# A change to a kernel

A Trainium2 kernel in Tile for eight cores. Each change is traced through the code before it is run; then its result is given, and at the end why.

## The inputs

From the reference program:

~~~python
kernel_name = 'mk_adaln_attn_ffn_d1_seqx_r4_553b1d'
~~~

The reference program's inputs, by name, type and shape, before any split over the cores:

~~~text
x: bfloat16 [8, 512, 256]
cond_1024: bfloat16 [8, 256]
L0_cond_Wx: bfloat16 [256, 256]
L0_cond_Wh: bfloat16 [256, 256]
L0_cond_b: bfloat16 [256]
L0_attn_A_log: bfloat16 [64]
L0_attn_D: bfloat16 [256]
L0_attn_C_re: bfloat16 [256, 64]
L0_attn_C_im: bfloat16 [256, 64]
L0_attn_log_dt: bfloat16 [256]
L0_cond2_W_f: bfloat16 [256, 256]
L0_cond2_b_f: bfloat16 [256]
L0_cond2_W_i: bfloat16 [256, 256]
L0_cond2_b_i: bfloat16 [256]
L0_cond2_W_h: bfloat16 [256, 256]
L0_cond2_b_h: bfloat16 [256]
L0_ffn_router_w: bfloat16 [256, 16]
L0_ffn_router_b: bfloat16 [16]
L0_ffn_w_gate: bfloat16 [16, 256, 352]
L0_ffn_w_up: bfloat16 [16, 256, 352]
L0_ffn_w_down: bfloat16 [16, 352, 256]
L0_ffn_sw_gate: bfloat16 [256, 352]
L0_ffn_sw_up: bfloat16 [256, 352]
L0_ffn_sw_down: bfloat16 [352, 256]
~~~

## The kernel

This version passes the check below. Parts that the changes do not touch are left out, as marked.

~~~python
import ml_dtypes
import numpy as np
import concourse.bass as bass
import concourse.tile as tile
from concourse import mybir
from concourse.kernels.custom_comms.mesh import tile_mesh_allgather_device
from concourse.replica_groups import get_cc_xor_peer_info
F32, F16, BF = mybir.dt.float32, mybir.dt.float16, mybir.dt.bfloat16
U32, U16, I32 = mybir.dt.uint32, mybir.dt.uint16, mybir.dt.int32
AF = mybir.ActivationFunctionType
OP = mybir.AluOpType
AX = mybir.AxisListType
SYNC = mybir.DependencyInfo(mybir.DependencyClass.Sync, mybir.DependencyReason.DATA)
NOSYNC = mybir.DependencyInfo(mybir.DependencyClass.NoSync, mybir.DependencyReason.SCHED_ONLY)
GROUPS = [list(range(8))]
ALL = ("core_a", "core_b", "hbm")
WARM = 18
NSEG = 64
E = 16
NT = 23
CAP = 640.0
TOL = 2.0 ** -8
NFIX = 16
OOB = 2000.0
def input_shard_spec():
    return {
        "x": (ALL, None, None),
        "cond_1024": (ALL, None),
        "L0_attn_C_re": (ALL, None),
        "L0_attn_log_dt": (ALL,),
    }
def _tables():
    p = np.arange(128)
    base = 8 * (p % 64) + p // 64
    kk = np.arange(512)
    fwd = np.zeros((128, 4, 1024), np.float16)
    for g in range(4):
        t = base + 2 * g
        ang = np.pi * ((t[:, None] * (2 * kk[None, :] + 1)) % 2048) / 1024.0
        fwd[:, g, :512] = np.cos(ang)
        fwd[:, g, 512:] = np.sin(ang)
    l = np.arange(512)
    inv = np.zeros((128, 8, 512), np.float16)
    for q in range(4):
# ... lines 45 to 47 left out
        inv[:, 4 + q, :] = np.sin(ang)
    return fwd, inv, base.astype(np.float32)
def kernel(tc, ins, outs):
    nc = tc.nc
    V, S, P, G, D = nc.vector, nc.scalar, nc.tensor, nc.gpsimd, nc.sync
# ... lines 53 to 69 left out
    mask_d = nc.inline_tensor(np.tile(lower, (1, 128)), name="lowmask")
    xin, out = ins["x"], outs[0]
    pid = nc.sync.partition_id()
    with tc.sbuf_pool(name="sb", bufs=1) as sb, tc.sbuf_pool(name="wk", bufs=2) as wk, \
            tc.psum_pool(name="ps", bufs=1) as ps:
        turns = []
        def pt(tag, shape=(128, 512), dt=F32, name=None):
            if tag == "u":
                tag = "bk"[len(turns) % 2]
                turns.append(tag)
            return ps.tile(list(shape), dt, tag=tag, bufs=2, name=name or "ps_" + tag)
        x_t = sb.tile([128, 4, 256], BF, name="x_t")
        D.dma_start(out=x_t[:], in_=xin[0].rearrange("(i p) d -> p i d", p=128))
        eyeb = sb.tile([128, 128], BF, name="eyeb")
        S.dma_start(out=eyeb[:], in_=eyeb_d[:, :])
        Wx = sb.tile([128, 2, 256], BF, name="Wx")
        D.dma_start(out=Wx[:], in_=ins["L0_cond_Wx"].rearrange("(k p) h -> p k h", p=128))
        Wh = sb.tile([128, 2, 256], BF, name="Wh")
        S.dma_start(out=Wh[:], in_=ins["L0_cond_Wh"].rearrange("(k p) h -> p k h", p=128))
        brow = sb.tile([128, 256], BF, name="brow")
        G.memset(brow[:], 0.0)
        row0 = sb.tile([2, 128], BF, name="row0")
        D.dma_start(out=row0[:], in_=ins["cond_1024"][0].rearrange("(k p) -> k p", p=128))
        G.dma_start(out=brow[0:1, :], in_=ins["L0_cond_b"].rearrange("(o d) -> o d", o=1))
        dtb = sb.tile([128, 16], BF, name="dtb")
        alb = sb.tile([128, 1], BF, name="alb")
        for h in range(2):
            D.dma_start(out=alb[64 * h:64 * h + 64, :], in_=ins["L0_attn_A_log"].rearrange("(n o) -> n o", o=1))
            D.dma_start(out=dtb[64 * h:64 * h + 64, :],
                        in_=ins["L0_attn_log_dt"][16 * h:16 * h + 16].rearrange("(o m) -> o m", o=1).to_broadcast([64, 16]))
        rows = sb.tile([8, 128], BF, name="rows")
        for i, n in enumerate(["L0_attn_D", "L0_cond2_b_f", "L0_cond2_b_i", "L0_cond2_b_h"]):
            G.dma_start(out=rows[2 * i:2 * i + 2, :], in_=ins[n].rearrange("(k p) -> k p", p=128))
        cst = sb.tile([128, 441], F32, name="cst")
        D.dma_start(out=cst[:], in_=cst_d[:, :])
        C16 = sb.tile([16, 2, 64], BF, name="C16")
        G.dma_start(out=C16[:], in_=ins["L0_attn_C_re"].rearrange("(h m) n -> m h n", h=2))
        fwd = sb.tile([128, 4, 1024], F16, name="fwd")
        D.dma_start(out=fwd[:], in_=fwd_d[:, :, :])
        gw_n = {}
        for n in ("W_f", "W_i", "W_h"):
            gw_n[n] = sb.tile([128, 2, 256], BF, name="n" + n)
            D.dma_start(out=gw_n[n][:], in_=ins["L0_cond2_" + n].rearrange("(k p) d -> p k d", p=128))
        inv = sb.tile([128, 8, 512], F16, name="inv", tag="inv")
        D.dma_start(out=inv[:], in_=inv_d[:, :, :])
        lmask = sb.tile([128, 8], F32, name="lmask")
        D.dma_start(out=lmask[:], in_=mask_d[bass.ds(pid, 1), :].rearrange("o (p r) -> (o p) r", p=128))
        rw = sb.tile([128, 2, E], BF, name="rw")
        D.dma_start(out=rw[:], in_=ins["L0_ffn_router_w"].rearrange("(k p) e -> p k e", p=128))
        rbp = sb.tile([128, E], BF, name="rbp")
        G.memset(rbp[:], 0.0)
        D.dma_start(out=rbp[0:1, :], in_=ins["L0_ffn_router_b"].rearrange("(o e) -> o e", o=1))
        wg = sb.tile([128, E + 1, 2, 352], BF, name="wg")
        wu = sb.tile([128, E + 1, 2, 352], BF, name="wu")
        wd = sb.tile([128, E + 1, 3, 256], BF, name="wd")
# ... lines 125 to 127 left out
        D.dma_start(out=wd[:, E, 0:2, :], in_=ins["L0_ffn_sw_down"][0:256].rearrange("(k p) f -> p k f", p=128))
        D.dma_start(out=wd[0:96, E, 2, :], in_=ins["L0_ffn_sw_down"][256:352])
# ... lines 130 to 135 left out
        ones_s = sb.tile([128, 128], BF, name="ones_s")
        V.memset(ones_s[:], 1.0)
        ones4 = sb.tile([128, 256], BF, name="ones4")
        V.memset(ones4[:], 1.0)
        zero = sb.tile([128, 512], F32, name="zero")
        G.memset(zero[:], 0.0)
        rw32 = sb.tile([128, 2, E], F32, name="rw32")
        G.tensor_copy(out=rw32[:], in_=rw[:])
        epsb = sb.tile([128, 1], F32, name="epsb")
        V.memset(epsb[:], 1e-8)
        xP = sb.tile([128, 2, 8, NSEG + 3], BF, name="xP")
# ... lines 147 to 157 left out
        h0v = sb.tile([128, 2], F32, name="h0v")
        vec = sb.tile([128, 8], F32, name="vec")
        Dv, bfv, biv, bhv = (vec[:, 2 * i:2 * i + 2] for i in range(4))
        eyeh = sb.tile([128, 128], F16, name="eyeh")
        V.tensor_copy(out=eyeh[:], in_=eyeb[:])
        hA = [sb.tile([128, 2, 2, 32], F16, name=f"hs{i}") for i in range(2)]
        uT = sb.tile([128, 2, 8, NSEG], F16, name="uT")
        latest = {}
        def seq(engine, inst):
            if engine in latest:
                tc.add_manual_dep(inst.ins, latest[engine].ins.name, NOSYNC, reason="in the order written")
            latest[engine] = inst
            return inst
        def mm(*args, **kw):
            return seq("PE", P.matmul(*args, skip_group_check=True, **kw))
        def turn_pe(*args):
            return seq("PE", P.transpose(*args))
        def act(**kw):
            return seq("ACT", S.activation(**kw))
        u4 = sb.tile([128, 4, 256], F16, name="u4")
        todo = []
        def fft_turn(U, g):
            pu = pt("a", (128, 256), F16, "pu")
            for h in range(2):
                turn_pe(pu[:, 128 * h:128 * h + 128],
                        uT[:, h, 2 * g:2 * g + 2, :].rearrange("p s k -> p (s k)"), eyeh[:])
            V.tensor_copy(out=u4[:, g, :], in_=pu[:])
            todo.extend((U, g, q) for q in (0, 4, 1, 5, 2, 6, 3, 7))
        def fft_queue(n):
            for U, g, q in todo[:n]:
                mm(U[q % 4][:, q // 4, :], lhsT=fwd[:, g, 128 * q:128 * q + 128], rhs=u4[:, g, :],
                   start=(g == 0 and q < 4), stop=(g == 3))
            del todo[:n]
        trib = sb.tile([128, 128], BF, name="trib")
        V.tensor_copy(out=trib[:], in_=cst[:, c_tri:c_tri + 128])
        i128 = sb.tile([128, 128], BF, name="i128")
        V.tensor_copy(out=i128[:], in_=cst[:, c_row:c_row + 128])
        alpha = sb.tile([128, 1], F32, name="alpha")
        dts = sb.tile([128, 16], F32, name="dts")
        nad = sb.tile([128, 16], F32, name="nad")
        arg2 = sb.tile([128, 16, 2, 4], F32, name="arg2")
        E2r = sb.tile([128, 16, 2, 4], F32, name="E2r")
        E2 = sb.tile([128, 16, 2, 2, 4], F16, name="E2")
        V.memset(E2[:], 0.0)
        E1 = sb.tile([128, 16, 2, 64], F16, name="E1", tag="e4")
        Kt = sb.tile([128, 4, 32], F16, name="Kt")
        Kmy = sb.tile([128, 256], F16, name="Kmy")
        Kall = sb.tile([128, 8, 256], F16, name="Kall")
        gwT = {}
        diagD = sb.tile([128, 2, 128], BF, name="diagD")
        def k_scales():
            pv = pt("k", (128, 8), BF, "pv")
            turn_pe(pv[:], rows[:], eyeb[0:8, 0:8])
            V.tensor_copy(out=vec[:], in_=pv[:])
            pc = pt("k", (128, 16), BF, "pc")
            turn_pe(pc[:], C16[:].rearrange("m h n -> m (h n)"), eyeb[0:16, 0:16])
            act(out=alpha[:], in_=alb[:], func=AF.Exp)
            act(out=dts[:], in_=dtb[:], func=AF.Exp)
            V.tensor_scalar(out=nad[:], in0=dts[:], scalar1=alpha[:], scalar2=-1.0, op0=OP.mult, op1=OP.mult)
            V.tensor_tensor(out=arg2[:].rearrange("p m s g -> p m (s g)"), in0=nad[:].unsqueeze(2).to_broadcast([128, 16, 8]),
                            in1=cst[:, c_g2:c_g2 + 8].unsqueeze(1).to_broadcast([128, 16, 8]), op=OP.mult)
            return pc
        def k_phases(pc):
            act(out=E2r[:], in_=arg2[:], func=AF.Exp)
            for h in range(2):
                half = slice(64 * h, 64 * h + 64)
                V.tensor_tensor(out=E2[half, :, h].rearrange("p m s g -> p m (s g)"), in0=E2r[half].rearrange("p m s g -> p m (s g)"),
                                in1=pc[half].unsqueeze(2).to_broadcast([64, 16, 8]), op=OP.mult)
        def k_rates(c):
            arg1 = wk.tile([128, 2, 64], F32, name="arg1", bufs=3)
            V.tensor_tensor(out=arg1[:], in0=nad[:, 2 * c:2 * c + 2].unsqueeze(2).to_broadcast([128, 2, 64]),
                            in1=cst[:, c_base:c_base + 64].unsqueeze(1).to_broadcast([128, 2, 64]), op=OP.mult)
            act(out=E1[:, 2 * c:2 * c + 2, 0, :], in_=arg1[:], func=AF.Exp)
            V.tensor_copy(out=E1[:, 2 * c:2 * c + 2, 1, :], in_=E1[:, 2 * c:2 * c + 2, 0, :])
        kps = {}
        def k_times(part):
            if part == 0:
                kps["pk"] = pt("k", (128, 16, 2, 2, 4), F32, "pk")
            pk = kps["pk"]
            for m in range(4 * part, 4 * part + 4):
                mm(pk[:, m].rearrange("p h s g -> p (h s g)"), lhsT=E1[:, m].rearrange("p s k -> p (s k)"),
                   rhs=E2[:, m].rearrange("p h s g -> p (h s g)"), start=(m == 0), stop=(m == 15))
            if part == 3:
                for s2 in range(2):
                    half = slice(64 * s2, 64 * s2 + 64)
                    for h in range(2):
                        V.tensor_copy(out=Kt[half, :, 16 * h:16 * h + 16].rearrange("p g m -> p m g"), in_=pk[half, :, h, s2, :])
        def k_spectrum(part):
            if part == 0:
                kps["pkf"] = pt("k", (128, 8, 32), F32, "pkf")
            pkf = kps["pkf"]
            for q in (part,):
                for g in range(4):
                    mm(pkf[:, q, :], lhsT=fwd[:, g, 128 * q:128 * q + 128], rhs=Kt[:, g, :],
                       start=(q == 0 and g == 0), stop=(g == 3))
            if part == 7:
                V.tensor_scalar(out=Kmy[:], in0=pkf[:].rearrange("p q m -> p (q m)"), scalar1=1.0 / 512.0, scalar2=None, op0=OP.mult)
                tile_mesh_allgather_device(tc, Kall[:], Kmy[:], "R p f -> S p R f", replica_groups=GROUPS)
        def gate_weights(n):
            gwT[n] = sb.tile([128, 2, 256], BF, name="T" + n)
            pw = pt("a", (128, 2, 256), BF, "pw")
            for k in range(2):
                for h in range(2):
                    turn_pe(pw[:, k, 128 * h:128 * h + 128], gw_n[n][:, h, 128 * k:128 * k + 128], eyeb[:])
            V.tensor_copy(out=gwT[n][:], in_=pw[:])
        xw = [pt("t", (128, 8, 2, 32), F32, f"xw{i}") for i in range(2)]
        def x_part(i, part):
            m, k = part // 3, part % 3
            if k < 2:
                mm(xw[i][:, :, m, :], lhsT=Wx[:, k, 128 * m:128 * m + 128], rhs=xT[:, k, :, 32 * i:32 * i + 32],
                   start=(part == 0), stop=False)
            else:
                mm(xw[i][:, :, m, :], lhsT=brow[:, 128 * m:128 * m + 128], rhs=ones4[:].rearrange("p (s k) -> p s k", k=32),
                   start=False, stop=False)
        between = {2 * j: [] for j in range(WARM + 9)}
        between.update({2 * j + 1: [] for j in range(WARM + 9)})
        def at(j, i, f, *args):
            between[2 * j + i].append(lambda: f(*args))
        def scales():
            kps["pc"] = k_scales()
# ... lines 278 to 288 left out
        U = []
        def start_fft():
            U.extend(pt("u", (128, 2, 256), F32, f"U{i}") for i in range(4))
# ... lines 292 to 300 left out
        def fill(i, j, m):
            if m == 0:
                pr[i, j // 2] = pt("ab"[i], (128, 2, 2, 32), F32, "pr")
            o = pr[i, j // 2][:, :, m, :]
            c = 3 + (j - WARM) // 8 + 32 * i
            s = (j - WARM) % 8
            for k in range(2):
                mm(o, lhsT=Wx[:, k, 128 * m:128 * m + 128], rhs=xP[:, k, s:s + 2, c:c + 32], start=(m == 0 and k == 0), stop=False)
            mm(o, lhsT=brow[:, 128 * m:128 * m + 128], rhs=ones_s[:, 0:64].rearrange("p (s k) -> p s k", s=2), start=False, stop=False)
        guess = sb.tile([128, 2, NSEG], F16, name="guess")
# ... lines 311 to 315 left out
        for j in range(WARM + 8):
# ... lines 317 to 321 left out
            for i in range(2):
                c0 = a if i == 0 else 0
                pre = pr[i, j // 2][:, j % 2] if j < WARM else xw[i][:, d]
                if prev is not None:
                    for k in range(2):
                        for m in range(2):
                            mm(pre[:, m, c0:], lhsT=Wh[:, k, 128 * m:128 * m + 128], rhs=prev[:, i, k, c0:],
                               start=False, stop=(k == 1))
                act(out=nxt[:, i, :, c0:], in_=pre[:, :, c0:], func=AF.Tanh)
                if j >= WARM:
                    V.tensor_copy(out=uT[:, :, d, 32 * i:32 * i + 32], in_=nxt[:, i])
                if j // 2 * 2 + 2 < WARM:
                    fill(i, j // 2 * 2 + 2, j % 2)
                if i == 1 and j == 0:
# ... lines 336 to 338 left out
                    for t in hA:
                        V.tensor_copy(out=t[:, 0, :, 0:3], in_=h0v[:].unsqueeze(2).to_broadcast([128, 2, 3]))
                for f in between[2 * j + i]:
                    f()
# ... lines 343 to 346 left out
        for h in range(2):
            V.tensor_scalar(out=diagD[:, h, :], in0=eyeb[:], scalar1=Dv[:, h:h + 1], scalar2=None, op0=OP.mult)
        gap = sb.tile([128, 2, NSEG - 1], F32, name="gap")
        G.tensor_tensor(out=gap[:], in0=guess[:, :, 1:NSEG], in1=uT[:, :, 7, 0:NSEG - 1], op=OP.subtract)
        G.tensor_tensor(out=gap[:], in0=gap[:], in1=gap[:], op=OP.mult)
        worst = sb.tile([128, 1], F32, name="worst")
        V.reduce_max(out=worst[:], in_=gap[:].rearrange("p m k -> p (m k)"), axis=AX.X)
        bad = sb.tile([128, 1], BF, name="bad")
        V.tensor_scalar(out=bad[:], in0=worst[:], scalar1=TOL * TOL, scalar2=None, op0=OP.is_gt)
        pbad = pt("t", (1, 1), F32, "pbad")
        P.matmul(pbad[:], lhsT=bad[:], rhs=ones_s[:, 0:1], start=True, stop=True)
        nbad = sb.tile([1, 1], I32, name="nbad")
        V.tensor_copy(out=nbad[:], in_=pbad[:])
        apart = nc.values_load(nbad[:], min_val=0, max_val=128,
                               skip_runtime_bounds_check_because="a count of at most 128 partitions")
        Us = sb.tile([128, 4, 2, 256], F16, name="Us", tag="e4")
        Y = sb.tile([128, 2, 4, 256], F16, name="Y")
        x1 = sb.tile([128, 2, 512], F16, name="x1")
        dummy = sb.tile([1, 4], F32, name="dummy")
        def conv(U, preload):
            if preload:
                S.activation(out=dummy[:, 0:1], in_=uT[0:1, 0, 7, 63:64], func=AF.Sigmoid)
            x1p = [pt("a", (128, 512), F32, "x1p") for h in range(2)]
            for h in range(2):
                P.matmul(x1p[h][:], lhsT=eyeb[:], rhs=xT[:, h].rearrange("p s k -> p k s"), start=True, stop=False)
                P.matmul(x1p[h][:], lhsT=diagD[:, h, :], rhs=uT[:, h].rearrange("p s k -> p k s"), start=False, stop=False)
            for i in range(4):
                S.activation(out=Us[:, i], in_=U[i][:], func=AF.Copy)
                uu = Us[:, i].rearrange("p c (r m) -> p c r m", m=32)
                kc, ks = (Kall[:, :, 32 * q:32 * q + 32].unsqueeze(1).to_broadcast([128, 2, 8, 32]) for q in (i, 4 + i))
                tA = wk.tile([128, 2, 256], F16, name="tA")
                tB = wk.tile([128, 2, 256], F16, name="tB")
                V.tensor_tensor(out=tA[:].rearrange("p c (r m) -> p c r m", m=32), in0=uu, in1=kc, op=OP.mult)
                (G if i % 2 == 1 else V).tensor_tensor(out=tB[:].rearrange("p c (r m) -> p c r m", m=32), in0=uu, in1=ks, op=OP.mult)
                V.tensor_tensor(out=Y[:, 0, i], in0=tA[:, 0], in1=tB[:, 1], op=OP.subtract)
                V.tensor_tensor(out=Y[:, 1, i], in0=tB[:, 0], in1=tA[:, 1], op=OP.add)
            if preload:
                scrap = pt("t", (128, 512), F32, "scrap")
                for i in range(3):
                    P.matmul(scrap[:], lhsT=eyeh[:], rhs=Us[:, i].rearrange("p c m -> p (c m)"), start=True, stop=True)
            for i in range(4):
                for c in range(2):
                    for h in range(2):
                        P.matmul(x1p[h][:], lhsT=Y[:, c, i, 128 * h:128 * h + 128], rhs=inv[:, 4 * c + i, :],
                                 start=False, stop=(i == 3 and c == 1))
            S.activation(out=x1[:, 0], in_=x1p[0][:], func=AF.Copy)
            V.tensor_copy(out=x1[:, 1], in_=x1p[1][:])
        conv(U, True)
        with tc.If(apart > 0):
            hc = sb.tile([128, 2], F16, name="hc")
            V.tensor_copy(out=hc[:], in_=h0v[:])
            with tc.For_i(0, NSEG) as kk:
                for s in range(8):
                    pr1 = pt("a", (128, 2), F32, "pr1")
                    for m in range(2):
                        cols = slice(128 * m, 128 * m + 128)
                        for k in range(2):
                            P.matmul(pr1[:, m:m + 1], lhsT=Wx[:, k, cols], rhs=xT[:, k, s, bass.ds(kk, 1)],
                                     start=(m == 0 and k == 0), stop=False, skip_group_check=True)
                        P.matmul(pr1[:, m:m + 1], lhsT=brow[:, cols], rhs=ones_s[:, 0:1], start=False, stop=False,
                                 skip_group_check=True)
                        for k in range(2):
                            P.matmul(pr1[:, m:m + 1], lhsT=Wh[:, k, cols], rhs=hc[:, k:k + 1], start=False, stop=(k == 1),
                                     skip_group_check=True)
                    S.activation(out=hc[:], in_=pr1[:], func=AF.Tanh)
                    V.tensor_copy(out=uT[:, :, s, bass.ds(kk, 1)], in_=hc[:].unsqueeze(2))
            U = [pt("u", (128, 2, 256), F32, f"V{i}") for i in range(4)]
            for g in range(4):
                fft_turn(U, g)
            fft_queue(32)
            conv(U, False)
        hT = sb.tile([128, 2, 512], F32, name="hT")
        hi = sb.tile([128, 2, 512], F16, name="hi")
        gt = sb.tile([128, 16, 512], F32, name="gt", tag="big")
        sf, si, gs, tc1, lnf, L, Gs, Q = ([gt[:, 2 * n + m, :] for m in range(2)] for n in range(8))
        Pn, r = si, Gs
        for m in range(2):
            pg = {}
            for n, tg in (("W_f", "u"), ("W_i", "u"), ("W_h", "t")):
                pg[n] = pt(tg, (128, 512), F32, "pg" + n)
                for k in range(2):
                    P.matmul(pg[n][:], lhsT=gwT[n][:, k, 128 * m:128 * m + 128], rhs=x1[:, k, :],
                             start=(k == 0), stop=(k == 1))
            S.activation(out=sf[m], in_=pg["W_f"][:], func=AF.Sigmoid, bias=bfv[:, m:m + 1])
            last_sig = S.activation(out=si[m], in_=pg["W_i"][:], func=AF.Sigmoid, bias=biv[:, m:m + 1])
            V.scalar_tensor_tensor(out=gs[m], in0=sf[m], scalar=epsb[:], in1=si[m], op0=OP.add, op1=OP.add)
            V.scalar_tensor_tensor(out=sf[m], in0=gs[m], scalar=epsb[:], in1=sf[m], op0=OP.mult, op1=OP.add)
            V.scalar_tensor_tensor(out=tc1[m], in0=pg["W_h"][:], scalar=bhv[:, m:m + 1], in1=si[m],
                                   op0=OP.add, op1=OP.mult)
        load_ln = S.preload_act_table_set("natural_log_exp_and_others")
        tc.add_manual_dep(load_ln.ins, last_sig.ins.name, NOSYNC, reason="one table switch")
        for m in range(2):
            ln = S.activation(out=gs[m], in_=gs[m], func=AF.Ln)
            tc.add_manual_dep(ln.ins, load_ln.ins.name, NOSYNC, reason="one table switch")
            ln = S.activation(out=lnf[m], in_=sf[m], func=AF.Ln)
            tc.add_manual_dep(ln.ins, load_ln.ins.name, NOSYNC, reason="one table switch")
            V.tensor_tensor_scan(out=L[m], data0=lnf[m], data1=gs[m], initial=0.0, op0=OP.add, op1=OP.subtract)
        for m in range(2):
            S.activation(out=r[m], in_=gs[m], func=AF.Exp, scale=-1.0)
            G.tensor_tensor(out=tc1[m], in0=tc1[m], in1=r[m], op=OP.mult)
            (G if m else V).tensor_tensor(out=sf[m], in0=sf[m], in1=r[m], op=OP.mult)
        for m in range(2):
            S.activation(out=Pn[m], in_=L[m], func=AF.Exp, scale=-1.0, bias=L[m][:, 511:512])
            S.activation(out=Q[m], in_=L[m], func=AF.Exp)
        for m in range(2):
            V.tensor_tensor_scan(out=Gs[m], data0=tc1[m], data1=sf[m], initial=0.0, op0=OP.add, op1=OP.mult)
# ... lines 453 to 462 left out
        htok = sb.tile([128, 4, 256], F16, name="htok")
        pht = pt("a", (128, 4, 256), F16, "pht")
        for k in range(2):
            for i in range(4):
                x = P.transpose(pht[:, i, 128 * k:128 * k + 128], hi[:, k, 128 * i:128 * i + 128], eyeh[:])
                tc.add_manual_dep(x.ins, last_pl.ins.name, NOSYNC, reason="router first")
        for i2 in range(2):
            S.activation(out=htok[:, 2 * i2:2 * i2 + 2, :], in_=pht[:, 2 * i2:2 * i2 + 2, :], func=AF.Copy)
        m8 = sb.tile([128, 4, 8], F32, name="m8")
        i8 = sb.tile([128, 4, 8], U32, name="i8")
# ... lines 473 to 476 left out
        ix = sb.tile([128, 2, 4], F32, name="ix")
        V.tensor_copy(out=ix[:], in_=i8[:, :, 0:2].rearrange("p i k -> p k i"))
        iota = cst[:, c_iota:c_iota + E]
        oh = sb.tile([128, 2, 4, E], F32, name="oh")
        V.tensor_tensor(out=oh[:], in0=iota.unsqueeze(1).unsqueeze(1).to_broadcast([128, 2, 4, E]),
                        in1=ix[:].unsqueeze(3).to_broadcast([128, 2, 4, E]), op=OP.is_equal)
        Mb = sb.tile([128, 4, E], BF, name="Mb")
        V.tensor_tensor(out=Mb[:], in0=oh[:, 0], in1=oh[:, 1], op=OP.add)
# ... lines 485 to 487 left out
        ppos = pt("t", (128, 4, E), F32, "ppos")
        P.matmul(ppos[:], lhsT=trib[:], rhs=Mb[:], start=True, stop=False, skip_group_check=True)
        for i in range(3):
            for i2 in range(i + 1, 4):
                last_pos = P.matmul(ppos[:, i2, :], lhsT=ones_s[:], rhs=Mb[:, i, :], start=False, stop=(i == 2), skip_group_check=True)
        gtm = sb.tile([128, E, 4], F32, name="gtm")
        V.tensor_tensor(out=gtm[:], in0=ptot[:].unsqueeze(2).to_broadcast([128, E, 4]),
                        in1=cst[:, c_thr:c_thr + 4].unsqueeze(1).to_broadcast([128, E, 4]), op=OP.is_gt)
        ntl = sb.tile([128, E], F32, name="ntl")
        V.reduce_sum(out=ntl[:], in_=gtm[:], axis=AX.X)
        tend = sb.tile([128, E], F32, name="tend")
        V.tensor_tensor_scan(out=tend[:], data0=ntl[:], data1=zero[:, 0:E], initial=0.0, op0=OP.add, op1=OP.add)
        gst = sb.tile([128, E], F32, name="gst")
        V.tensor_tensor(out=gst[:], in0=tend[:], in1=ntl[:], op=OP.subtract)
        gsl = sb.tile([128, 4, E], F32, name="gsl")
        V.scalar_tensor_tensor(out=gsl[:], in0=gst[:].unsqueeze(1).to_broadcast([128, 4, E]), scalar=128.0, in1=ppos[:],
                               op0=OP.mult, op1=OP.add)
        etm = sb.tile([128, E], F32, name="etm")
        V.tensor_scalar(out=etm[:], in0=tend[:], scalar1=cst[:, c_p:c_p + 1], scalar2=None, op0=OP.is_le)
        etc = sb.tile([128, 1], F32, name="etc")
        V.reduce_sum(out=etc[:], in_=etm[:], axis=AX.X)
        etb = sb.tile([128, 1], BF, name="etb")
        V.tensor_copy(out=etb[:], in_=etc[:])
        pet = pt("a", (1, 32), F32, "pet")
        P.matmul(pet[:], lhsT=etb[:], rhs=eyeb[:, 0:32], start=True, stop=True)
        slot = sb.tile([128, 2, 4], F32, name="slot")
        tmp = sb.tile([128, 2, 4, E], F32, name="slot_tmp")
        V.tensor_tensor(out=tmp[:], in0=oh[:], in1=gsl[:].unsqueeze(1).to_broadcast([128, 2, 4, E]), op=OP.mult)
        V.reduce_sum(out=slot[:], in_=tmp[:], axis=AX.X)
        eti = sb.tile([1, NT], I32, name="eti")
        V.tensor_copy(out=eti[:], in_=pet[:, 0:NT])
        def tile_slots(t0, t1):
            n = t1 - t0
            tau = cst[:, c_tau + t0:c_tau + t1]
            aa = sb.tile([128, 2, n, 4], F32, name=f"aa{t0}")
            for k in range(2):
                V.scalar_tensor_tensor(out=aa[:, k], in0=tau.unsqueeze(2).to_broadcast([128, n, 4]), scalar=-128.0,
                                       in1=slot[:, k].unsqueeze(1).to_broadcast([128, n, 4]), op0=OP.mult, op1=OP.add)
            V.scalar_tensor_tensor(out=aa[:], in0=aa[:], scalar=-128.0, in1=aa[:], op0=OP.mult, op1=OP.max)
            last = V.tensor_tensor(out=stau[:, t0:t1], in0=aa[:, 0], in1=aa[:, 1], op=OP.min)
            in0t = sb.tile([128, n, 4], F32, name=f"in0t{t0}")
            V.tensor_tensor(out=in0t[:], in0=aa[:, 0], in1=aa[:, 1], op=OP.is_lt)
            V.tensor_tensor(out=rdst[:, t0:t1], in0=cst[:, c_dst:c_dst + 4].unsqueeze(1).to_broadcast([128, n, 4]), in1=in0t[:],
                            op=OP.subtract)
            return last
        stau = sb.tile([128, NT, 4], BF, name="stau")
        rdst = sb.tile([128, NT, 4], F16, name="rdst")
        routed = tile_slots(0, NFIX)
        def load_experts(t0, t1):
            _, regs = nc.values_load_multi_w_load_instructions(
                eti[0:1, t0:t1], engines=[mybir.EngineType.PE], min_val=0, max_val=E,
                skip_runtime_bounds_check_because="a count of at most 16 thresholds")
            return list(regs)
        ev = dict(zip(range(NFIX), load_experts(0, NFIX)))
        ET = mybir.EngineType
        over = nc.values_load(eti[0:1, NFIX:NFIX + 1], engines=[ET.PE, ET.Activation, ET.DVE, ET.Pool], min_val=0, max_val=E,
                              skip_runtime_bounds_check_because="a count of at most 16 thresholds")
        cnt = sb.tile([128, E], F32, name="cnt")
        x = V.tensor_copy(out=cnt[:], in_=ptot[:])
        tc.add_manual_dep(x.ins, routed.ins.name, NOSYNC, reason="routing first")
        call = sb.tile([128, 8, E], F32, name="call")
        tile_mesh_allgather_device(tc, call[:], cnt[:], "R p f -> S p R f", replica_groups=GROUPS)
        dl = sb.tile([128, 4, E], F32, name="dl")
        x = V.tensor_tensor(out=dl[:], in0=pl[:], in1=m8[:, :, 0:1].to_broadcast([128, 4, E]), op=OP.subtract)
        ex = sb.tile([128, 4, E], F32, name="ex")
        last_exp = S.activation(out=ex[:], in_=dl[:], func=AF.Exp)
        basep = sb.tile([128, 4, 256], F32, name="basep", tag="e4")
        acts = sb.tile([128, 3, 512], BF, name="acts")
        for f in range(3):
            w_f = min(128, 352 - 128 * f)
            pgt = pt("u", (128, 512), F32, "pgt")
            pup = pt("u", (128, 512), F32, "pup")
            for (pp_, w_) in ((pgt, wg), (pup, wu)):
                for k in range(2):
                    x = P.matmul(pp_[0:w_f, :], lhsT=w_[:, E, k, 128 * f:128 * f + w_f], rhs=hi[:, k, :], start=(k == 0), stop=(k == 1))
                    tc.add_manual_dep(x.ins, (last_pl if f < 1 else last_pos).ins.name, NOSYNC, reason="routing first")
            sg = wk.tile([128, 512], BF, name="sg", bufs=2)
            sl = S.activation(out=sg[0:w_f, :], in_=pgt[0:w_f, :], func=AF.Silu)
            tc.add_manual_dep(sl.ins, last_exp.ins.name, NOSYNC, reason="one table switch")
            su = wk.tile([128, 512], BF, name="su", bufs=2)
            S.activation(out=su[0:w_f, :], in_=pup[0:w_f, :], func=AF.Copy)
            G.tensor_tensor(out=acts[0:w_f, f, :], in0=su[0:w_f, :], in1=sg[0:w_f, :], op=OP.mult)
        comb = nc.dram_tensor("comb", [1024, 256], BF)
        acts3 = [sb.tile([128, 384], BF, name=f"act{i}") for i in range(3)]
        for t in acts3:
            G.memset(t[:, 352:384], 0.0)
        pidx = pt("t", (128, NT), F32, "pidx")
        scat = []
        def dispatch(t):
            Pm = wk.tile([128, 4, 128], F16, name="Pm", bufs=3)
            V.tensor_tensor(out=Pm[:], in0=i128[:].unsqueeze(1).to_broadcast([128, 4, 128]),
                            in1=stau[:, t, :].unsqueeze(2).to_broadcast([128, 4, 128]), op=OP.is_equal)
            pxs = pt("a", (128, 2, 128), F32, "pxs")
            for k in range(2):
                for i in range(4):
                    P.matmul(pxs[:, k, :], lhsT=htok[:, i, 128 * k:128 * k + 128], rhs=Pm[:, i, :],
                             start=(k == 0 and i == 0), stop=(i == 3), skip_group_check=True)
            for i in range(4):
                P.matmul(pidx[:, t:t + 1], lhsT=Pm[:, i, :], rhs=rdst[:, t, i:i + 1],
                         start=(t == 0 and i == 0), stop=(i == 3), skip_group_check=True)
            Xs = wk.tile([128, 2, 128], BF, name="Xs", bufs=3)
            S.activation(out=Xs[:], in_=pxs[:], func=AF.Copy)
            return Xs
        def upgate(t, Xs):
            pgt = pt("u", (128, 352), F32, "pgt")
            pup = pt("u", (128, 352), F32, "pup")
            for (pp_, w_) in ((pgt, wg), (pup, wu)):
                for k in range(2):
                    P.matmul(pp_[:], lhsT=Xs[:, k, :], rhs=w_[:, bass.ds(ev[t], 1), k, :].rearrange("p o f -> p (o f)"),
                             start=(k == 0), stop=(k == 1))
            sg = wk.tile([128, 352], BF, name="sgr", bufs=3)
            S.activation(out=sg[:], in_=pgt[:], func=AF.Silu)
            act = acts3[t % 3]
            V.tensor_tensor(out=act[:, 0:352], in0=pup[:], in1=sg[:], op=OP.mult)
            return act,
        def turn(t, act):
            pat = pt("t", (128, 3, 128), BF, "pat")
            for f in range(3):
                P.transpose(pat[:, f, :], act[:, 128 * f:128 * f + 128], eyeb[:])
            actT = wk.tile([128, 3, 128], BF, name="actT", bufs=3)
            V.tensor_copy(out=actT[:], in_=pat[:])
            return actT,
        def down(t, actT):
            py = pt("a", (128, 256), F32, "py")
            for f in range(3):
                P.matmul(py[:], lhsT=actT[:, f, :], rhs=wd[:, bass.ds(ev[t], 1), f, :].rearrange("p o f -> p (o f)"),
                         start=(f == 0), stop=(f == 2))
            dsti = wk.tile([128, 1], U32, name="dsti", bufs=4)
            V.tensor_scalar(out=dsti[:], in0=pidx[:, t:t + 1], scalar1=OOB, scalar2=None, op0=OP.add)
            ysb = wk.tile([128, 256], BF, name="ysb", bufs=4)
            S.activation(out=ysb[:], in_=py[:], func=AF.Copy)
            scat.append(G.indirect_dma_start(out=comb[:, :], out_offset=bass.IndirectOffsetOnAxis(ap=dsti[:], axis=0),
                                             in_=ysb[:], in_offset=None, bounds_check=1023, oob_is_err=False))
        def shared_down(i2):
            po = pt("u", (128, 2, 256), F32, "po")
            for ii in range(2):
                i = 2 * i2 + ii
                for k in range(2):
                    P.matmul(po[:, ii, 128 * k:128 * k + 128], lhsT=x1[:, k, 128 * i:128 * i + 128], rhs=eyeh[:],
                             start=(ii == 0 and k == 0), stop=False, skip_group_check=True)
                    P.matmul(po[:, ii, 128 * k:128 * k + 128], lhsT=hi[:, k, 128 * i:128 * i + 128], rhs=eyeh[:],
                             start=False, stop=False, skip_group_check=True)
                for f in range(3):
                    w_f = min(128, 352 - 128 * f)
                    P.matmul(po[:, ii, :], lhsT=acts[0:w_f, f, 128 * i:128 * i + 128], rhs=wd[0:w_f, E, f, :],
                             start=False, stop=(f == 2), skip_group_check=True)
            S.activation(out=basep[:, 2 * i2:2 * i2 + 2, :], in_=po[:], func=AF.Copy)
        def experts(t0, t1, i0, i1, st):
            for it in range(i0, i1):
                if t0 <= it - 3:
                    down(it - 3, *st.pop(it - 3))
                if t0 <= it - 2 < t1:
                    st[it - 2] = turn(it - 2, *st[it - 2])
                if t0 <= it - 1 < t1:
                    st[it - 1] = upgate(it - 1, st[it - 1])
                if it < t1:
                    st[it] = dispatch(it)
                if it in (1, 2):
                    shared_down(it - 1)
        st = {}
        experts(0, NFIX, 0, NFIX + 3, st)
        with tc.If(over < E):
            tile_slots(NFIX, NT)
            ev.update(zip(range(NFIX, NT), load_experts(NFIX, NT)))
            experts(NFIX, NT, NFIX, NT + 3, {})
        Z = sb.tile([128, 4], F32, name="Z")
        zi = V.reduce_sum(out=Z[:], in_=ex[:], axis=AX.X)
        tc.add_manual_dep(zi.ins, routed.ins.name, NOSYNC, reason="routing first")
        t2e = sb.tile([128, 4, E], F32, name="t2e")
        zi = V.tensor_tensor(out=t2e[:], in0=ex[:], in1=oh[:, 1], op=OP.mult)
        tc.add_manual_dep(zi.ins, routed.ins.name, NOSYNC, reason="routing first")
        e2 = sb.tile([128, 4], F32, name="e2")
        V.reduce_sum(out=e2[:], in_=t2e[:], axis=AX.X)
        den = sb.tile([128, 4], F32, name="den")
        V.scalar_tensor_tensor(out=den[:], in0=Z[:], scalar=1e-9, in1=e2[:], op0=OP.mult, op1=OP.add)
        V.tensor_scalar(out=den[:], in0=den[:], scalar1=1.0, scalar2=None, op0=OP.add)
        v = sb.tile([128, 2, 4], F32, name="v")
        V.reciprocal(out=v[:, 0, :], in_=den[:])
        V.tensor_tensor(out=v[:, 1, :], in0=v[:, 0, :], in1=e2[:], op=OP.mult)
        offm = sb.tile([128, E, 8], F32, name="offm")
        V.tensor_tensor(out=offm[:], in0=call[:].rearrange("p r e -> p e r"),
                        in1=lmask[:].unsqueeze(1).to_broadcast([128, E, 8]), op=OP.mult)
        off = sb.tile([128, E], F32, name="off")
        V.reduce_sum(out=off[:], in_=offm[:], axis=AX.X)
        pos = sb.tile([128, 4, E], F32, name="pos")
        V.scalar_tensor_tensor(out=pos[:], in0=gst[:].unsqueeze(1).to_broadcast([128, 4, E]), scalar=-128.0, in1=gsl[:],
                               op0=OP.mult, op1=OP.add)
        V.tensor_tensor(out=pos[:], in0=pos[:], in1=off[:].unsqueeze(1).to_broadcast([128, 4, E]), op=OP.add)
        V.tensor_scalar(out=pos[:], in0=pos[:], scalar1=CAP, scalar2=None, op0=OP.is_lt)
        wt = sb.tile([128, 2, 4], F32, name="wt")
        V.tensor_tensor(out=tmp[:], in0=oh[:], in1=pos[:].unsqueeze(1).to_broadcast([128, 2, 4, E]), op=OP.mult)
        V.reduce_sum(out=wt[:], in_=tmp[:], axis=AX.X)
        V.tensor_tensor(out=wt[:], in0=wt[:], in1=v[:], op=OP.mult)
        dgw = sb.tile([128, 2, 4, 128], F16, name="dgw")
        for k in range(2):
            for i in range(4):
                G.tensor_scalar(out=dgw[:, k, i, :], in0=eyeh[:], scalar1=wt[:, k, i:i + 1], scalar2=None, op0=OP.mult)
        for a in range(len(scat)):
            for b in range(a):
                tc.declare_no_dep(scat[a].ins, scat[b].ins, reason="their rows are disjoint")
        crow = sb.tile([128, 8, 256], BF, name="crow", tag="inv")
        ld = D.dma_start(out=crow[:], in_=comb[:, :].rearrange("(p r) c -> p r c", p=128))
        for a in scat:
            tc.add_manual_dep(ld.ins, a.ins.name, mybir.DependencyInfo(mybir.DependencyClass.Sync, mybir.DependencyReason.DATA), reason="rows scattered")
        mine = sb.tile([128, 4, 256], BF, name="mine")
        for i2 in range(2):
            po = pt("a", (128, 2, 256), F32, "po")
            first = True
            for ii in range(2):
                i = 2 * i2 + ii
                for k in range(2):
                    P.matmul(po[:, ii, :], lhsT=dgw[:, k, i, :], rhs=crow[:, 2 * i + k, :],
                             start=first, stop=(k == 1), skip_group_check=True)
                    first = False
            V.tensor_tensor(out=mine[:, 2 * i2:2 * i2 + 2, :], in0=po[:], in1=basep[:, 2 * i2:2 * i2 + 2, :], op=OP.add)
        every = sb.tile([128, 8, 4, 256], BF, name="every", tag="big")
        with tc.collective(replica_groups=GROUPS, shared_outs=[every[:]], sems=2) as cc:
            for arm in tc.SwitchCoreId([ET.Pool]):
                rank = arm.logical % 8
                def to_first(r):
                    return get_cc_xor_peer_info(arm.logical - rank + r, r, node_id_4=arm.node_id_4)
                peer = to_first(rank)
                for i2 in range(2):
                    cc.remote_dma(every[:, rank, 2 * i2:2 * i2 + 2, :], mine[:, 2 * i2:2 * i2 + 2, :], remote_sem=cc.sems[i2],
                                  pid=peer.peer_pid, routing_id=peer.peer_routing_id, dma_engine_mask=peer.peer_dma_mask)
                if rank == 0:
                    for i2 in range(2):
                        cc.wait_inc(cc.sems[i2], sum(to_first(r).peer_dma_mask.bit_count() for r in range(8)),
                                    acquire=[every[:, :, 2 * i2:2 * i2 + 2, :]])
        with tc.If(pid == 0):
            for i2 in range(2):
                for r8 in range(8):
                    D.dma_start(out=out[r8, 256 * i2:256 * i2 + 256].rearrange("(i p) c -> p i c", p=128),
                                in_=every[:, r8, 2 * i2:2 * i2 + 2, :])
~~~

## The check

Each version is built for the chip and then run in the instruction-level simulator with its race detector on. The run must end, and the outputs must be finite and agree with the reference within bounds. A version can fail by a data race, a semaphore race, a deadlock, NaN or inf, wrong values, a read of memory that it has not written, or a refusal by the build. The simulator fills memory that was never written with NaN and refuses most reads of bytes that still belong to an earlier tile. Tile gives a tile its slot at its first write; tiles of one tag take their slots in the order in which the code first writes them, while other ready work may be reordered; a deadlock over slots is found when the kernel is built. The race detector takes semaphore waits and drains, with what follows from them, as order. Queue order serves between TensorE's matmuls and transposes, except in the row-tile case below; on another engine it does not order a compute instruction's write after an earlier compute instruction's read, whatever the distance. It also counts as data races, when nothing orders them, two engines on one PSUM bank and 32-partition quadrant, reads included; two matmuls from different row tiles of one tiling mode into one bank and quadrant; and two Pool instructions in which different Q7 cores both read or both write the same 16 partitions, the cores being counted from each operand's start partition. A wait on an engine's compute instruction covers its earlier compute instructions. Most reads of SBUF or PSUM bytes last written under another tensor's name are refused, padding included.

## Change 1, to the kernel above

~~~diff
--- before.py
+++ after.py
@@ -21,6 +21,7 @@
 CAP = 640.0
 TOL = 2.0 ** -8
 NFIX = 16
+LATE = 3
 OOB = 2000.0
 def input_shard_spec():
     return {
@@ -104,7 +105,7 @@
         D.dma_start(out=cst[:], in_=cst_d[:, :])
         C16 = sb.tile([16, 2, 64], BF, name="C16")
         G.dma_start(out=C16[:], in_=ins["L0_attn_C_re"].rearrange("(h m) n -> m h n", h=2))
-        fwd = sb.tile([128, 4, 1024], F16, name="fwd")
+        fwd = sb.tile([128, 4, 1024], F16, name="fwd", tag="fwd")
         D.dma_start(out=fwd[:], in_=fwd_d[:, :, :])
         gw_n = {}
         for n in ("W_f", "W_i", "W_h"):
@@ -360,7 +361,7 @@
         apart = nc.values_load(nbad[:], min_val=0, max_val=128,
                                skip_runtime_bounds_check_because="a count of at most 128 partitions")
         Us = sb.tile([128, 4, 2, 256], F16, name="Us", tag="e4")
-        Y = sb.tile([128, 2, 4, 256], F16, name="Y")
+        Y = sb.tile([128, 2, 4, 256], F16, name="Y", tag="Y")
         x1 = sb.tile([128, 2, 512], F16, name="x1")
         dummy = sb.tile([1, 4], F32, name="dummy")
         def conv(U, preload):
@@ -415,7 +416,7 @@
                 fft_turn(U, g)
             fft_queue(32)
             conv(U, False)
-        hT = sb.tile([128, 2, 512], F32, name="hT")
+        hT = sb.tile([128, 2, 512], F32, name="hT", tag="Y")
         hi = sb.tile([128, 2, 512], F16, name="hi")
         gt = sb.tile([128, 16, 512], F32, name="gt", tag="big")
         sf, si, gs, tc1, lnf, L, Gs, Q = ([gt[:, 2 * n + m, :] for m in range(2)] for n in range(8))
@@ -516,6 +517,7 @@
         V.reduce_sum(out=slot[:], in_=tmp[:], axis=AX.X)
         eti = sb.tile([1, NT], I32, name="eti")
         V.tensor_copy(out=eti[:], in_=pet[:, 0:NT])
+        firsts = {}
         def tile_slots(t0, t1):
             n = t1 - t0
             tau = cst[:, c_tau + t0:c_tau + t1]
@@ -527,6 +529,7 @@
             last = V.tensor_tensor(out=stau[:, t0:t1], in0=aa[:, 0], in1=aa[:, 1], op=OP.min)
             in0t = sb.tile([128, n, 4], F32, name=f"in0t{t0}")
             V.tensor_tensor(out=in0t[:], in0=aa[:, 0], in1=aa[:, 1], op=OP.is_lt)
+            firsts[t0] = in0t
             V.tensor_tensor(out=rdst[:, t0:t1], in0=cst[:, c_dst:c_dst + 4].unsqueeze(1).to_broadcast([128, n, 4]), in1=in0t[:],
                             op=OP.subtract)
             return last
@@ -540,8 +543,10 @@
             return list(regs)
         ev = dict(zip(range(NFIX), load_experts(0, NFIX)))
         ET = mybir.EngineType
-        over = nc.values_load(eti[0:1, NFIX:NFIX + 1], engines=[ET.PE, ET.Activation, ET.DVE, ET.Pool], min_val=0, max_val=E,
-                              skip_runtime_bounds_check_because="a count of at most 16 thresholds")
+        def tile_exists(t):
+            return nc.values_load(eti[0:1, t:t + 1], engines=[ET.PE, ET.Activation, ET.DVE, ET.Pool], min_val=0, max_val=E,
+                                  skip_runtime_bounds_check_because="a count of at most 16 thresholds") < E
+        more = tile_exists(NFIX)
         cnt = sb.tile([128, E], F32, name="cnt")
         x = V.tensor_copy(out=cnt[:], in_=ptot[:])
         tc.add_manual_dep(x.ins, routed.ins.name, NOSYNC, reason="routing first")
@@ -568,13 +573,22 @@
             S.activation(out=su[0:w_f, :], in_=pup[0:w_f, :], func=AF.Copy)
             G.tensor_tensor(out=acts[0:w_f, f, :], in0=su[0:w_f, :], in1=sg[0:w_f, :], op=OP.mult)
         comb = nc.dram_tensor("comb", [1024, 256], BF)
-        acts3 = [sb.tile([128, 384], BF, name=f"act{i}") for i in range(3)]
-        for t in acts3:
+        for h in range(2):
+            D.dma_start(out=comb[512 * h:512 * h + 512, :].rearrange("(p r) c -> p (r c)", p=128), in_=zero[:].bitcast(BF))
+        acts5 = [sb.tile([128, 384], BF, name=f"act{i}") for i in range(5)]
+        for t in acts5:
             G.memset(t[:, 352:384], 0.0)
         pidx = pt("t", (128, NT), F32, "pidx")
         scat = []
+        late = sb.tile([128, LATE, 6, 128], F16, name="late", tag="fwd")
+        turned, late_y = {}, {}
+        wsel = sb.tile([128, LATE, 4], F16, name="wsel")
+        def is_late(t):
+            return NFIX - LATE <= t < NFIX
+        def work(t, shape, dt, name, bufs):
+            return wk.tile(shape, dt, name=name, bufs=bufs) if t < NFIX else wk.tile(shape, dt, name=name + "_over", bufs=1)
         def dispatch(t):
-            Pm = wk.tile([128, 4, 128], F16, name="Pm", bufs=3)
+            Pm = work(t, [128, 4, 128], F16, "Pm", 3)
             V.tensor_tensor(out=Pm[:], in0=i128[:].unsqueeze(1).to_broadcast([128, 4, 128]),
                             in1=stau[:, t, :].unsqueeze(2).to_broadcast([128, 4, 128]), op=OP.is_equal)
             pxs = pt("a", (128, 2, 128), F32, "pxs")
@@ -582,10 +596,16 @@
                 for i in range(4):
                     P.matmul(pxs[:, k, :], lhsT=htok[:, i, 128 * k:128 * k + 128], rhs=Pm[:, i, :],
                              start=(k == 0 and i == 0), stop=(i == 3), skip_group_check=True)
+            if is_late(t):
+                pT = pt("u", (128, 4, 128), F16, "pT")
+                for i in range(4):
+                    P.transpose(pT[:, i, :], Pm[:, i, :], eyeh[:])
+                turned[t] = late[:, t - NFIX + LATE, 0:4, :]
+                S.activation(out=turned[t], in_=pT[:], func=AF.Copy)
             for i in range(4):
-                P.matmul(pidx[:, t:t + 1], lhsT=Pm[:, i, :], rhs=rdst[:, t, i:i + 1],
+                P.matmul(pidx[:, t:t + 1], lhsT=Pm[:, i, :], rhs=wsel[:, t - NFIX + LATE, i:i + 1] if is_late(t) else rdst[:, t, i:i + 1],
                          start=(t == 0 and i == 0), stop=(i == 3), skip_group_check=True)
-            Xs = wk.tile([128, 2, 128], BF, name="Xs", bufs=3)
+            Xs = work(t, [128, 2, 128], BF, "Xs", 3)
             S.activation(out=Xs[:], in_=pxs[:], func=AF.Copy)
             return Xs
         def upgate(t, Xs):
@@ -595,16 +615,16 @@
                 for k in range(2):
                     P.matmul(pp_[:], lhsT=Xs[:, k, :], rhs=w_[:, bass.ds(ev[t], 1), k, :].rearrange("p o f -> p (o f)"),
                              start=(k == 0), stop=(k == 1))
-            sg = wk.tile([128, 352], BF, name="sgr", bufs=3)
+            sg = work(t, [128, 352], BF, "sgr", 3)
             S.activation(out=sg[:], in_=pgt[:], func=AF.Silu)
-            act = acts3[t % 3]
+            act = acts5[t % 3] if t < NFIX else acts5[3 + t % 2]
             V.tensor_tensor(out=act[:, 0:352], in0=pup[:], in1=sg[:], op=OP.mult)
             return act,
         def turn(t, act):
             pat = pt("t", (128, 3, 128), BF, "pat")
             for f in range(3):
                 P.transpose(pat[:, f, :], act[:, 128 * f:128 * f + 128], eyeb[:])
-            actT = wk.tile([128, 3, 128], BF, name="actT", bufs=3)
+            actT = work(t, [128, 3, 128], BF, "actT", 3)
             V.tensor_copy(out=actT[:], in_=pat[:])
             return actT,
         def down(t, actT):
@@ -612,9 +632,15 @@
             for f in range(3):
                 P.matmul(py[:], lhsT=actT[:, f, :], rhs=wd[:, bass.ds(ev[t], 1), f, :].rearrange("p o f -> p (o f)"),
                          start=(f == 0), stop=(f == 2))
-            dsti = wk.tile([128, 1], U32, name="dsti", bufs=4)
+            if is_late(t):
+                wsl = wk.tile([128, 1], F32, name="wsl", bufs=LATE)
+                V.tensor_copy(out=wsl[:], in_=pidx[:, t:t + 1])
+                late_y[t] = late[:, t - NFIX + LATE, 4:6, :].rearrange("p a c -> p (a c)")
+                S.activation(out=late_y[t], in_=py[:], func=AF.Copy, scale=wsl[:])
+                return
+            dsti = work(t, [128, 1], U32, "dsti", 4)
             V.tensor_scalar(out=dsti[:], in0=pidx[:, t:t + 1], scalar1=OOB, scalar2=None, op0=OP.add)
-            ysb = wk.tile([128, 256], BF, name="ysb", bufs=4)
+            ysb = work(t, [128, 256], BF, "ysb", 4)
             S.activation(out=ysb[:], in_=py[:], func=AF.Copy)
             scat.append(G.indirect_dma_start(out=comb[:, :], out_offset=bass.IndirectOffsetOnAxis(ap=dsti[:], axis=0),
                                              in_=ysb[:], in_offset=None, bounds_check=1023, oob_is_err=False))
@@ -645,11 +671,7 @@
                 if it in (1, 2):
                     shared_down(it - 1)
         st = {}
-        experts(0, NFIX, 0, NFIX + 3, st)
-        with tc.If(over < E):
-            tile_slots(NFIX, NT)
-            ev.update(zip(range(NFIX, NT), load_experts(NFIX, NT)))
-            experts(NFIX, NT, NFIX, NT + 3, {})
+        experts(0, NFIX, 0, NFIX - LATE, st)
         Z = sb.tile([128, 4], F32, name="Z")
         zi = V.reduce_sum(out=Z[:], in_=ex[:], axis=AX.X)
         tc.add_manual_dep(zi.ins, routed.ins.name, NOSYNC, reason="routing first")
@@ -682,23 +704,38 @@
         for k in range(2):
             for i in range(4):
                 G.tensor_scalar(out=dgw[:, k, i, :], in0=eyeh[:], scalar1=wt[:, k, i:i + 1], scalar2=None, op0=OP.mult)
+        w01 = sb.tile([128, 4], F32, name="w01")
+        V.tensor_tensor(out=w01[:], in0=wt[:, 0], in1=wt[:, 1], op=OP.subtract)
+        wl = sb.tile([128, LATE, 4], F32, name="wl")
+        V.tensor_tensor(out=wl[:], in0=firsts[0][:, NFIX - LATE:], in1=w01[:].unsqueeze(1).to_broadcast([128, LATE, 4]), op=OP.mult)
+        V.tensor_tensor(out=wsel[:], in0=wl[:], in1=wt[:, 1].unsqueeze(1).to_broadcast([128, LATE, 4]), op=OP.add)
+        def overflow(t):
+            t1 = min(t + 2, NT)
+            ev.update(zip(range(t, t1), load_experts(t, t1)))
+            experts(t, t1, t, t1 + 3, {})
+            if t1 < NT:
+                with tc.If(tile_exists(t1)):
+                    overflow(t1)
+        with tc.If(more):
+            tile_slots(NFIX, NT)
+            overflow(NFIX)
+        experts(0, NFIX, NFIX - LATE, NFIX, st)
         for a in range(len(scat)):
             for b in range(a):
                 tc.declare_no_dep(scat[a].ins, scat[b].ins, reason="their rows are disjoint")
         crow = sb.tile([128, 8, 256], BF, name="crow", tag="inv")
         ld = D.dma_start(out=crow[:], in_=comb[:, :].rearrange("(p r) c -> p r c", p=128))
         for a in scat:
-            tc.add_manual_dep(ld.ins, a.ins.name, mybir.DependencyInfo(mybir.DependencyClass.Sync, mybir.DependencyReason.DATA), reason="rows scattered")
+            tc.add_manual_dep(ld.ins, a.ins.name, SYNC, reason="rows scattered")
+        experts(0, NFIX, NFIX, NFIX + 3, st)
         mine = sb.tile([128, 4, 256], BF, name="mine")
         for i2 in range(2):
-            po = pt("a", (128, 2, 256), F32, "po")
-            first = True
-            for ii in range(2):
-                i = 2 * i2 + ii
-                for k in range(2):
-                    P.matmul(po[:, ii, :], lhsT=dgw[:, k, i, :], rhs=crow[:, 2 * i + k, :],
-                             start=first, stop=(k == 1), skip_group_check=True)
-                    first = False
+            po = pt("u", (128, 2, 256), F32, "po")
+            parts = [(turned[t][:, i, :], late_y[t], i) for t in range(NFIX - LATE, NFIX - 1) for i in (2 * i2, 2 * i2 + 1)]
+            parts += [(dgw[:, k, i, :], crow[:, 2 * i + k, :], i) for i in (2 * i2, 2 * i2 + 1) for k in range(2)]
+            parts += [(turned[NFIX - 1][:, i, :], late_y[NFIX - 1], i) for i in (2 * i2, 2 * i2 + 1)]
+            for n, (w_, y_, i) in enumerate(parts):
+                P.matmul(po[:, i % 2, :], lhsT=w_, rhs=y_, start=(n == 0), stop=(n >= len(parts) - 2), skip_group_check=True)
             V.tensor_tensor(out=mine[:, 2 * i2:2 * i2 + 2, :], in0=po[:], in1=basep[:, 2 * i2:2 * i2 + 2, :], op=OP.add)
         every = sb.tile([128, 8, 4, 256], BF, name="every", tag="big")
         with tc.collective(replica_groups=GROUPS, shared_outs=[every[:]], sems=2) as cc:
~~~

### Trace

1. Hunks, in order.
- `LATE = 3`.
- `fwd` gets tag "fwd", and `Y` gets tag "Y", which `hT` joins.
- `firsts[t0]` keeps `in0t`.
- `tile_exists` and `more` replace `over`.
- `comb` is zeroed by two SP DMAs, and `acts3` becomes `acts5`.
- New tiles are `late` (tag "fwd"), `wsel`, `w01`, `wl`, `wsl`, and the `_over` tags with bufs=1.
- `dispatch` gets `pT` on tag "u" and `wsel` as moving operand for tiles 13..15.
- `down` stores late tiles in `late` instead of scattering them.
- The overflow If is nested in pairs and placed after the weight arithmetic. `experts` is split into 0..12, 13..15 and 16..18.
- The final sum adds late parts on tag "u".

2. Do the shared slots turn over legally? `Y` is 2*4*256*2 = 4096 B and `hT` is 2*512*4 = 4096 B. The last read of `Y` is in `conv(U, False)` inside `tc.If(apart > 0)`, traced before `hT`. `fwd` is 8192 B and `late` is 3*6*128*2 = 4608 B. The last `fwd` read is `fft_queue(32)` in that same If, and the first `late` write is in `dispatch(13)`. Writers and readers follow in code order, so no slot cycle arises.

3. Space growth: two `act` tiles 1536, `Pm_over` 1024, `Xs_over` 512, `sgr_over` 704, `actT_over` 768, `ysb_over` 512, and the small tiles about 260 with padding. That is about 5.3 KB, less 4096 saved by `hT`: about 1.2 KB net. Adding the printed tiles gives roughly 211,700 B against the about 208 KiB that the Trainium skill's SBUF page leaves. Some lines are omitted, so the total is not closed here; it remains a small risk.

4. Loop split. Call one runs `it` 0..12: down reaches 9, turn 10, upgate 11, dispatch 12. `st` then holds 10 as actT, 11 as act, 12 as Xs. Call two, `it` = 13: down(10), turn(11), upgate(12), dispatch(13). `it` = 15: down(12), turn(13), upgate(14), dispatch(15). Call three, `it` = 16: down(13), turn(14), upgate(15), no dispatch; `it` = 18: down(15). Each tile gets every stage once, and the scatters of 10..12 enter `scat` before `ld` is given its dependencies.

5. Overflow: `experts(16, 18, 16, 21, {})`. `it` 16 dispatch 16; 17 upgate 16, dispatch 17; 18 turn 16, upgate 17; 19 down 16, turn 17; 20 down 17. With bufs=1, is `Xs_over` of 17 first written before 16 is read? No: `upgate(it - 1...)` precedes `dispatch(it)`. `actT_over`: down(16) precedes turn(17). `acts5[3 + t % 2]` alternates 3 and 4. The last call, (22, 23, 22, 26), reaches down(22) at `it` = 25. Own tags keep Xs(12), act(11) = `acts5[2]` and actT(10) alive across the If.

6. PSUM: "a", "b", "k", "t" with bufs 2 fill 8 banks. `pT` is 4*128*2 = 1024 B, inside one bank, F16 in and out with `eyeh`, unit step. `pT` takes one turn and its reader is the ACT copy, so the shifted parity holds nothing open. `pidx` keeps one "t" slot and `pat` uses the other. Only t = 0 starts `pidx`; columns 13..22 have clear bits and are overwritten by their first matmul, then accumulated for i = 1..3. The If's columns coming before 13..15 changes nothing.

7. Is `wsel` written before its first read? It is written by `V.tensor_tensor(out=wsel[:]...)` before `experts(0, NFIX, NFIX - LATE, NFIX, st)`, and dispatch 0..12 and 16..22 use `rdst`. `firsts[0][:, 13:]` is [128, 3, 4], matching `wl`. Value: in0*(wt0-wt1)+wt1, the weight of the choice whose slot lies in that tile. Two choices are different experts and a tile has one expert, so one weight applies.

8. Late arithmetic: `pT` is [slot, token], and as lhsT it gives out[token] = sum over slots of one-hot times y. `wsl` is weight per slot, fp32 [128,1], used as ACT scale; the Trainium skill's ScalarE page permits a per-partition scale operand. `late_y` is [128, 256] F16. An unused late tile gives zero one-hot, zero Xs and zero wsl, hence zero contribution.

9. `comb` rows of late tiles are no longer scattered. Who writes them? The zero DMAs: `zero` bitcast is [128, 1024], and half of comb is 128 x 4 x 256. Sizes match and `zero` was memset.

10. Are the zero writes ordered before every scatter? The first scatter overlaps them and keeps that dependency; only scatter pairs are declared free. If later scatters were tracked against scat[0] alone, does removing that edge expose them? Pool must wait for the zero DMAs before issuing scat[0], and later scatters are issued on the same sequencer after it. The Trainium skill's DMA page places a DMA's semaphore wait on the issuing sequencer. So they follow, unless the scheduler moved scat[1] ahead, which its later inputs make unlikely. `ld` waits on all scatters by `SYNC`, and so follows the zeros too.

11. Final sum: `parts` has 4 + 4 + 2 = 10 entries per i2. n = 0 clears the bank, the first write to each half overwrites, the rest add. The last two entries are i = 2*i2 and 2*i2+1, so stops match both halves. `turned` and `late_y` are written before, by down(15) at the latest.

12. Control: `tile_exists(t1)` loads on PE, ACT, DVE and Pool, the engines used in the bodies. SP has no work inside. PE needs registers for ev 10..15 plus pairs, fewer than the 16 live at the start. `eti` holds 23 entries and the t1 that `tile_exists` loads reaches 22 at most (18, 20, 22).

13. Weighing: nothing certain was found. The riskiest new access is the zeroing of `comb` against scatters freed from each other, closed by the wait before scat[0] on Pool and by `tc.add_manual_dep(ld.ins, a.ins.name, SYNC...)`. The remaining doubts are space and that ordering. The forecast is a pass.

Verdict before the run: it passes the check (chance of passing: 77 in 100).

### Result

The version passed the check.

## Why change 1 passed

A near version deadlocked:

~~~text
concourse.bass_interp.DeadlockException: Deadlock detected!
Tile Xs_2012 (needed by I-1973, BassTileConditionalBlock from kernel.py::708) is waiting for a slot of tag 'Xs' (without tag= or offset=, a tile's tag is its name) of pool 'wk' (bufs=3); only 1 of that tag's slots is held (by Xs_1933), but this control-flow block can't start until as many are free as its body uses.
If the tiles on a line above must be live at the same time, raise bufs= for their tag or give some of them another tag.
Core 0, ins I-2299, InstMatmult from kernel.py::629 deadlocked waiting for instruction I-2288, InstMatmult from kernel.py::629 to start in instruction I-2299
[cut]
~~~

From that version to this one (the hunks that bear on the fault; 6 others are left out):

~~~diff
--- before.py
+++ after.py
@@ -574,6 +576,6 @@
         for h in range(2):
             D.dma_start(out=comb[512 * h:512 * h + 512, :].rearrange("(p r) c -> p (r c)", p=128), in_=zero[:].bitcast(BF))
-        acts3 = [sb.tile([128, 384], BF, name=f"act{i}") for i in range(3)]
-        for t in acts3:
+        acts5 = [sb.tile([128, 384], BF, name=f"act{i}") for i in range(5)]
+        for t in acts5:
             G.memset(t[:, 352:384], 0.0)
         pidx = pt("t", (128, NT), F32, "pidx")
@@ -584,6 +586,8 @@
         def is_late(t):
             return NFIX - LATE <= t < NFIX
+        def work(t, shape, dt, name, bufs):
+            return wk.tile(shape, dt, name=name, bufs=bufs) if t < NFIX else wk.tile(shape, dt, name=name + "_over", bufs=1)
         def dispatch(t):
-            Pm = wk.tile([128, 4, 128], F16, name="Pm", bufs=3)
+            Pm = work(t, [128, 4, 128], F16, "Pm", 3)
             V.tensor_tensor(out=Pm[:], in0=i128[:].unsqueeze(1).to_broadcast([128, 4, 128]),
                             in1=stau[:, t, :].unsqueeze(2).to_broadcast([128, 4, 128]), op=OP.is_equal)
@@ -602,5 +606,5 @@
                 P.matmul(pidx[:, t:t + 1], lhsT=Pm[:, i, :], rhs=wsel[:, t - NFIX + LATE, i:i + 1] if is_late(t) else rdst[:, t, i:i + 1],
                          start=(t == 0 and i == 0), stop=(i == 3), skip_group_check=True)
-            Xs = wk.tile([128, 2, 128], BF, name="Xs", bufs=3)
+            Xs = work(t, [128, 2, 128], BF, "Xs", 3)
             S.activation(out=Xs[:], in_=pxs[:], func=AF.Copy)
             return Xs
@@ -621,5 +625,5 @@
             for f in range(3):
                 P.transpose(pat[:, f, :], act[:, 128 * f:128 * f + 128], eyeb[:])
-            actT = wk.tile([128, 3, 128], BF, name="actT", bufs=3)
+            actT = work(t, [128, 3, 128], BF, "actT", 3)
             V.tensor_copy(out=actT[:], in_=pat[:])
             return actT,
~~~

The place that could most easily break is the overflow If, traced between `experts(0, NFIX, 0, NFIX - LATE, st)` and `experts(0, NFIX, NFIX - LATE, NFIX, st)`. Tile 12's `Xs`, tile 11's `act` and tile 10's `actT` are written before it and read after it.

The near version took the block's `Xs` tiles from the same tag with bufs=3. Its message says the block "can't start until as many are free as its body uses", with one slot held by `Xs_1933` (likely tile 12's). The block was refused with two of the three slots free, so its body uses all three. The held slot is freed only after `upgate(12)`, traced behind the block. That is a cycle, since `upgate(12)` also first writes PSUM tiles of tags that the block's body first writes before it, and so cannot go ahead of the block. The rule comes from the message, not from a skill page.

Here `work` gives tiles from `NFIX` on the tag `name + "_over"`, bufs=1, so the block asks nothing of `Xs`. `actT` had the same shape: tile 10's slot was held while the body drew on the same tag of three slots. The message does not name it.

`acts5[3 + t % 2]` closes another fault that the near version hid: `acts3[t % 3]` let tile 17 overwrite tile 11's entry 2 before `turn(11)`, giving wrong values when that tile is taken (not run).

On a chip. No chip run of this version is shown, and a pass in the simulator leaves that open.

The trace in hindsight. Step 5 decided it: it named the three tiles that live across the If and their separate tags. It did not state that, in the near version, the block can't start until as many slots of the tag `Xs` are free as its body uses, and step 13 instead ranked the zeroing of `comb` as riskiest. Step 3's growth recounts to 5056 B plus about 256 B padded, less 4096 B. Step 10's reordering remark, "its later inputs make unlikely", is a guess. The result settles that space fits and that the detector reported no race on `comb` in the runs made.

To carry over. When a Tile If is moved between stages of a software pipeline, list the tiles written before it and read after it. Check that the body's tiles neither need the held slots of their tags nor rewrite the same fixed buffers.
